# FFN weight table sums: six smaller pieces through a two-room term buffer with one semaphore per room, and layer-norm scratch moved into the ALiBi buffer

A Trainium2 kernel in raw Bass, reviewed for correctness before it was run.

## The reference

~~~python
import numpy as np
import jax
import jax.numpy as jnp
def _softmax(x, axis=-1):
    return jax.nn.softmax(x, axis=axis)
def _gelu(x):
    return jax.nn.gelu(x, approximate=True)
def _silu(x):
    return jax.nn.silu(x)
def _sigmoid(x):
    return jax.nn.sigmoid(x)
def _layernorm(x, axis=-1, eps=1e-05):
    m = jnp.mean(x, axis=axis, keepdims=True)
    v = jnp.var(x, axis=axis, keepdims=True)
    return (x - m) / jnp.sqrt(v + eps)
def _scatter_add(tgt, idx, src, axis=0):
    return tgt.at[idx].add(src)
def _segment_sum(src, seg, n):
    return jax.ops.segment_sum(src, seg, n)
kernel_name = 'mk_prb_d1_jaxref_r8_34a4c9'
def setup_inputs(seed: int=0):
    np.random.seed(seed)
    _w = jnp.asarray
    def _L0_attn_setup():
        import jax, jax.numpy as jnp
        import numpy as np
        NUM_HEADS = 16
        HEAD_SIZE = 128
        def _alibi_mask(seq_len: int, num_heads: int) -> jnp.ndarray:
            if num_heads <= 8:
                slopes = jnp.asarray([1.0 / 2.0 ** i for i in range(num_heads)], dtype=jnp.float32)
            else:
                slopes = jnp.asarray([1.0 / 2.0 ** (i / 2.0) for i in range(num_heads)], dtype=jnp.float32)
            i = jnp.arange(seq_len)[:, None]
            j = jnp.arange(seq_len)[None, :]
            base = jnp.where(j <= i, -(i - j).astype(jnp.float32), -jnp.inf)
            return slopes[:, None, None] * base
        key = jax.random.key(seed)
        ks = jax.random.split(key, 5)
        H = 256
        s = 0.02
        return {'x': jax.random.normal(ks[0], (2, 256, H), dtype=jnp.float32), 'qkv_w': jax.random.normal(ks[1], (H, 3 * NUM_HEADS * HEAD_SIZE), dtype=jnp.float32) * s, 'qkv_b': jax.random.normal(ks[2], (3 * NUM_HEADS * HEAD_SIZE,), dtype=jnp.float32) * s, 'out_w': jax.random.normal(ks[3], (NUM_HEADS * HEAD_SIZE, H), dtype=jnp.float32) * s, 'out_b': jax.random.normal(ks[4], (H,), dtype=jnp.float32) * s}
    _L0_attn_in = _L0_attn_setup()
    def _L0_ffn_setup():
        import jax, jax.numpy as jnp
        import numpy as np
        HIDDEN = 256
        INTER = 688
        LUT_SIZE = 16
        def _ghost_linear(x, idx, lut):
            w = lut[idx]
            return jnp.einsum('bsh,oh->bso', x, w)
        key = jax.random.key(seed)
        k_x, k_lut, k_g, k_u, k_d = jax.random.split(key, 5)
        x = jax.random.normal(k_x, (2, 512, HIDDEN), dtype=jnp.float32)
        lut = jax.random.normal(k_lut, (LUT_SIZE,), dtype=jnp.float32) * 0.02
        gate_idx = jax.random.randint(k_g, (INTER, HIDDEN), 0, LUT_SIZE, dtype=jnp.int32)
        up_idx = jax.random.randint(k_u, (INTER, HIDDEN), 0, LUT_SIZE, dtype=jnp.int32)
        down_idx = jax.random.randint(k_d, (HIDDEN, INTER), 0, LUT_SIZE, dtype=jnp.int32)
        return {'x': x, 'lut': lut, 'gate_idx': gate_idx, 'up_idx': up_idx, 'down_idx': down_idx}
    _L0_ffn_in = _L0_ffn_setup()
    _d = {'L0_attn_x': _L0_attn_in['x'], 'L0_attn_qkv_w': _L0_attn_in['qkv_w'], 'L0_attn_qkv_b': _L0_attn_in['qkv_b'], 'L0_attn_out_w': _L0_attn_in['out_w'], 'L0_attn_out_b': _L0_attn_in['out_b'], 'L0_ffn_lut': _L0_ffn_in['lut'], 'L0_ffn_gate_idx': _L0_ffn_in['gate_idx'], 'L0_ffn_up_idx': _L0_ffn_in['up_idx'], 'L0_ffn_down_idx': _L0_ffn_in['down_idx']}
    _x0 = _d['L0_attn_x']
    _d['L0_attn_x'] = jax.random.normal(jax.random.fold_in(jax.random.key(seed), 1), (1, 1024, 256), dtype=_x0.dtype)
    del _x0
    return _d
def reference(L0_attn_x, L0_attn_qkv_w, L0_attn_qkv_b, L0_attn_out_w, L0_attn_out_b, L0_ffn_lut, L0_ffn_gate_idx, L0_ffn_up_idx, L0_ffn_down_idx):
    def _L0_attn_ref(x, qkv_w, qkv_b, out_w, out_b):
        import jax, jax.numpy as jnp
        import numpy as np
        NUM_HEADS = 16
        HEAD_SIZE = 128
        def _alibi_mask(seq_len: int, num_heads: int) -> jnp.ndarray:
            if num_heads <= 8:
                slopes = jnp.asarray([1.0 / 2.0 ** i for i in range(num_heads)], dtype=jnp.float32)
            else:
                slopes = jnp.asarray([1.0 / 2.0 ** (i / 2.0) for i in range(num_heads)], dtype=jnp.float32)
            i = jnp.arange(seq_len)[:, None]
            j = jnp.arange(seq_len)[None, :]
            base = jnp.where(j <= i, -(i - j).astype(jnp.float32), -jnp.inf)
            return slopes[:, None, None] * base
        b, s, h = x.shape
        qkv = x @ qkv_w + qkv_b
        q, k, v = jnp.split(qkv, 3, axis=-1)
        def to_heads(t):
            return t.reshape(b, s, NUM_HEADS, HEAD_SIZE).transpose(0, 2, 1, 3)
        q, k, v = (to_heads(q), to_heads(k), to_heads(v))
        scores = jnp.einsum('bhid,bhjd->bhij', q, k) + _alibi_mask(s, NUM_HEADS)[None]
        attn = jax.nn.softmax(scores, axis=-1)
        ctx = jnp.einsum('bhij,bhjd->bhid', attn, v)
        ctx = ctx.transpose(0, 2, 1, 3).reshape(b, s, NUM_HEADS * HEAD_SIZE)
        return ctx @ out_w + out_b
    def _L0_ffn_ref(x, lut, gate_idx, up_idx, down_idx):
        import jax, jax.numpy as jnp
        import numpy as np
        HIDDEN = 256
        INTER = 688
        LUT_SIZE = 16
        def _ghost_linear(x, idx, lut):
            w = lut[idx]
            return jnp.einsum('bsh,oh->bso', x, w)
        gate = _ghost_linear(x, gate_idx, lut)
        up = _ghost_linear(x, up_idx, lut)
        h = jax.nn.silu(gate) * up
        return _ghost_linear(h, down_idx, lut)
    x = L0_attn_x
    xn = _layernorm(x, axis=-1)
    x = x + _L0_attn_ref(xn, L0_attn_qkv_w, L0_attn_qkv_b, L0_attn_out_w, L0_attn_out_b) + _L0_ffn_ref(xn, L0_ffn_lut, L0_ffn_gate_idx, L0_ffn_up_idx, L0_ffn_down_idx)
    return x
_drawn_inputs = setup_inputs
def setup_inputs(seed=0):
    import zlib
    import numpy as np
    out = dict(_drawn_inputs(seed))
    spreads = {}
    factors = {'L0_attn_qkv_b': 2.88, 'L0_attn_out_b': 2.934}
    for name, (base, spread) in spreads.items():
        noise = np.random.default_rng([zlib.crc32(name.encode()), seed]).standard_normal(out[name].shape)
        drawn = base * np.exp(spread * noise) if base else spread * noise
        out[name] = jnp.asarray(drawn.astype(out[name].dtype))
    for name, factor in factors.items():
        out[name] = (out[name] * factor).astype(out[name].dtype)
    return out
~~~

## The kernel before

This version passed the check below.

Parts that the change does not touch are left out, as marked.

~~~python
from contextlib import ExitStack
import concourse.bass as bass
from concourse import mybir
ALU = mybir.AluOpType
ACT = mybir.ActivationFunctionType
F32 = mybir.dt.float32
F32R = mybir.dt.float32r
I32 = mybir.dt.int32
U8 = mybir.dt.uint8
P = 128
S, HID, HEADS, D = 1024, 256, 16, 128
INTER, LUT = 688, 16
EPS = 1e-5
KT = HID // P
NT = S // P
HALF = 512
PAIRS = HEADS // 2
FT = -(-INTER // P)
MASKED = -1.0e38
X_LOADS = slice(0, 2), slice(2, 4), slice(4, NT)
LN_STEPS = 6
WARM_UP = 22
QK_W_AT = 6
V_W_AT = 2
O_W_AT = 7
ALIBI_AT = 3
TERM_AT = (0, 2, 4, 6)
SUM_AT = (1, 3, 5, 7)
LAG = 3
QT = 4
LAST_HEAD = HEADS - 1
GROUPS = [1] * QT + [2] * (NT - QT)
SLOT_W = [(i + 5) * P for i in range(4)]
SLOT_AT = [sum(SLOT_W[:i]) for i in range(4)]
B32 = 32
QUADS = P // B32
BAND_TIGHT = 3 * B32
BAND = QT * P + 3 * BAND_TIGHT + P
PT_TIGHT = 384
PT_UPPER = 3 * PT_TIGHT + HALF
PT_COLS = PT_UPPER + QUADS * BAND
MOVES = QUADS * QUADS
CHUNKS = 4
REST = INTER - (FT - 1) * P
UP_AT = -(-REST // 32) * 32
PIECE = 4 * P
DOWN_AT = (FT - 1) * PIECE + KT * P
WF = DOWN_AT + FT * HID
PIECES = -(-WF // PIECE)
TERMS = 4
LUT_PIECE = WF // TERMS
def pt_at(j):
    return j * PT_TIGHT
def first_tile(j):
    return min(max(0, j - QT), 2)
FIRST, STEADY, LAST = "first", "steady", "last"
UNITS = {
    FIRST: [
        (("q1", -1), ("k1", 1), ("v0", 2), ("nk0", 3), ("v1", 3), ("nq0", 4), ("v2", 5), ("v3", 6)),
        (("q1", 0), ("k1", 1), ("nk0", 2), ("_pv0", 2), ("nq0", 4), ("_pv1-", 7), ("_pv1", 7), ("pv0", 7)),
    ],
    STEADY: [
        (("q1", 0), ("k1", 1), ("nk0", 2), ("_out0", 3), ("nq0", 4), ("_out1", 5), ("_pv1-", 7), ("_pv1", 7),
# ... lines 64 to 66 left out
    ],
    LAST: [
        (("q1", 0), ("k1", 1), ("nk0", 2), ("_out0", 3), ("nq0", 4), ("_out1", 5), ("_pv1-", 7), ("_pv1", 7),
         ("v0", 7), ("v1", 7)),
# ... lines 71 to 74 left out
TAIL = (("turn", 4), ("turn", 5), ("gate_up", 0), ("out", 0), ("out", 1), ("turn", 6), ("gate_up", 1),
# ... lines 76 to 80 left out
def is_split(name):
    return "out" not in name
def counted(kind, only):
    return [(p, name) for p in range(2) for name, _ in units_of(kind, p) if only(name)]
def number(n, kind, p, name, only=lambda name: True):
    here = counted(kind, only).index((p, name)) + 1
    per = len(counted(STEADY, only))
    return n * per + 2 + here - (0 if kind == FIRST else per - len(counted(FIRST, only)))
def last_of(n, kind, p, *names):
    names = [name for name, _ in units_of(kind, p) if name in names]
# ... lines 91 to 94 left out
def bank_of(kind, p, name):
    return (number(0 if kind == FIRST else 2, kind, p, name) - 1) % 2
def block_ffn(nc, x, w_qk, w_v, w_o, b_qkv, b_out, lut, idx, out):
    with ExitStack() as ctx:
        def sb(name, shape, dt=F32):
            return ctx.enter_context(nc.sbuf_tensor(name, shape, dt))
        def sem(name):
            return ctx.enter_context(nc.semaphore(name))
# ... lines 103 to 108 left out
        p_t = [sb(f"p_t_{s}", [P, PT_COLS], F32R) for s in ("hi", "lo")]
        ctx_t = [sb(f"ctx_t_{s}", [P, 2, S], F32R) for s in ("hi", "lo")]
        qk_raw = sb("qk_raw", [P, KT, 2 * D])
        qk_w = [sb(f"qk_w_{s}", [P, 2, KT, 2 * D], F32R) for s in ("hi", "lo")]
        v_raw = sb("v_raw", [P, KT, 2 * D])
        v_w = [sb(f"v_w_{s}", [P, KT, 2 * D], F32R) for s in ("hi", "lo")]
        o_raw = sb("o_raw", [P, 2, HID])
        o_w = [sb(f"o_w_{s}", [P, 2, HID], F32R) for s in ("hi", "lo")]
        blocks = sb("blocks", [P, QUADS * BAND])
        alibi = sb("alibi", [P, 2, S])
        codes = sb("codes", [P, WF], U8)
        w_ffn = sb("w_ffn", [P, WF])
        term = sb("term", [P, LUT_PIECE])
        ident = sb("ident", [P, P])
        bias = sb("bias", [P, HEADS, 3])
        bias_now = sb("bias_now", [P, 2, 3])
        table = sb("table", [P, LUT])
        entry = sb("entry", [P, LUT])
        pad = sb("pad", [P, 4 * NT + 5])
        neg_max = sb("neg_max", [P, 2 * NT])
        row_sum = sb("row_sum", [P, 2 * NT])
        inv_sum = sb("inv_sum", [P, 2 * NT])
        stats = sb("stats", [P, NT, 6])
        moments = sb("moments", [P, NT, 2])
        ln = sb("ln", [P, 3, NT])
        eps = sb("eps", [P, 1])
        ps_s = ctx.enter_context(nc.psum_tensor("ps_s", [P, 2, S], F32))
        ps_t = ctx.enter_context(nc.psum_tensor("ps_t", [P, 2, HALF], F32))
        ps_u = ctx.enter_context(nc.psum_tensor("ps_u", [P, 2, HALF], F32))
        x_landed = [sem(f"x{load}_landed") for load in range(len(X_LOADS))]
        bias_landed, small_landed = sem("bias_landed"), sem("small_landed")
        idx_landed, qk_landed = sem("idx_landed"), sem("qk_landed")
        v_landed, o_landed, stored = sem("v_landed"), sem("o_landed"), sem("stored")
        xn_turned, scores_done, p_turned = sem("xn_turned"), sem("scores_done"), sem("p_turned")
        unit_done, gate_up_done, down_done = sem("unit_done"), sem("gate_up_done"), sem("down_done")
        root_done, xn_hi, exp_done, p_hi = sem("root_done"), sem("xn_hi"), sem("exp_done"), sem("p_hi")
        unit_hi, qk_w_hi, v_w_hi, o_w_hi = sem("unit_hi"), sem("qk_w_hi"), sem("v_w_hi"), sem("o_w_hi")
        ffn_w_hi, silu_done, h_hi_done = sem("ffn_w_hi"), sem("silu_done"), sem("h_hi_done")
        ln_step, xn_ready, xn_lo = sem("ln_step"), sem("xn_ready"), sem("xn_lo")
        bias_ready = sem("bias_ready")
        cleared, codes_ready, alibi_ready = sem("cleared"), sem("codes_ready"), sem("alibi_ready")
        scores_masked, inv_ready, p_lo = sem("scores_masked"), sem("inv_ready"), sem("p_lo")
        blocks_turned, blocks_moved = sem("blocks_turned"), sem("blocks_moved")
        upper_normed, upper_hi, upper_lo = sem("upper_normed"), sem("upper_hi"), sem("upper_lo")
        unit_used, term_ready = sem("unit_used"), sem("term_ready")
        h_ready, h_lo_done, out_ready = sem("h_ready"), sem("h_lo_done"), sem("out_ready")
        h_padded = sem("h_padded")
        based = sem("based")
        iota_done, made, normed, term_added = sem("iota_done"), sem("made"), sem("normed"), sem("term_added")
        qk_w_lo, v_w_lo, o_w_lo, ffn_w_lo = sem("qk_w_lo"), sem("v_w_lo"), sem("o_w_lo"), sem("ffn_w_lo")
        block = ctx.enter_context(nc.Block())
        xn = work[:, 0:NT * HID].rearrange("p (t h) -> p t h", t=NT)
        def slot(i, width=None):
            at = SLOT_AT[i % 4]
            return work[:, at:at + (width or (i + 1) * P)]
        def turned(i, g):
            return range(4 * g, min(4 * g + 4, i + 1))
        def p_rows(part, i, g):
            js, iq = turned(i, g), i % QT
            if i < QT:
                at = pt_at(0) + iq * P
                return p_t[part][:, at:at + len(js) * PT_TIGHT].rearrange("p (j q) -> p j q", q=PT_TIGHT)[:, :, 0:P]
            off, step = (min(iq, 2) * P, PT_TIGHT) if g else (iq * P, HALF)
            at = PT_UPPER + g * QT * HALF + iq * P - off
            rows = p_t[part][:, at:at + len(js) * step].rearrange("p (j q) -> p j q", q=step)
            return rows[:, :, off:off + P]
        def band_rows(bands, iq, g, count):
            bands = bands.rearrange("p (a x) -> p a x", x=BAND)
            step = BAND_TIGHT if g else P
            off = min(iq * B32, 2 * B32) if g else iq * B32
            at = g * QT * P + iq * B32 - off
            rows = bands[:, :, at:at + count * step].rearrange("p a (j y) -> p a j y", y=step)
            return rows[:, :, :, off:off + B32]
        def chunk_rows(part, chunk):
            bands = p_t[part][:, PT_UPPER:].rearrange("p (a x) -> p a x", x=BAND)
            if chunk < 2:
                return bands[:, :, chunk * 2 * P:(chunk + 1) * 2 * P]
            at = QT * P
            if chunk == 2:
                return bands[:, :, at:at + BAND_TIGHT + P]
            at += 2 * BAND_TIGHT + first_tile(6) * B32
# ... lines 190 to 213 left out
        def unit_bias(p, name):
            if "pv" not in name and "v" in name:
                return None
            which = 2 if "pv" in name else int("k" in name)
            return bias_now[:, parity_of(p, name), which:which + 1]
        def column(tensor, n, p):
            if isinstance(n, int):
                return tensor[:, 2 * n + p:2 * n + p + 1]
            return tensor[:, bass.ds(2 * n + p, 1)]
        def ffn_w(part, at, width):
            piece, in_piece = at // PIECE, at % PIECE
            if piece < 2:
                in_piece += piece * PIECE
                return k_all[part][:, 0, in_piece:in_piece + width]
            if piece < 4:
                return qk_w[part][:, piece - 2, :, :].rearrange("p a b -> p (a b)")[:, in_piece:in_piece + width]
            in_piece += (piece - 4) * PIECE
            return p_t[part][:, in_piece:in_piece + width]
        def piece_of(piece):
            return piece * PIECE, min(PIECE, WF - piece * PIECE)
        def rows_of(u):
            return slice(0, P if u % FT < FT - 1 else UP_AT)
        def h_tile(part, u):
            at = (u % 4) * HALF
            if u < 2:
                return q_all[part][:, at:at + HALF]
            if u < 4:
                return k_all[part][:, 1, at - S:at - S + HALF]
            room = (v[part][:, :, :], ctx_t[part][:, :, :])[u // 4 - 1]
            return room.rearrange("p a b -> p (a b)")[:, at:at + HALF]
        def silu_tile(u):
            return term[:, (u % 2) * HALF:(u % 2 + 1) * HALF]
        def h_raw(u):
            return alibi[:, 0, (u % 2) * HALF:(u % 2 + 1) * HALF]
        def all_pairs(engine, pair):
            pair(0, FIRST)
            with engine.Fori(1, PAIRS - 1) as n:
                pair(n, STEADY)
            pair(PAIRS - 1, LAST)
        @block.sync
        def _(sp):
            x_t = x.rearrange("(t p) h -> p t h", p=P)
            for load, tiles in enumerate(X_LOADS):
                sp.dma_start(acc[:, tiles, :], x_t[:, tiles, :]).then_inc(x_landed[load], 16)
            sp.dma_start(qk_raw[:, :, :], w_qk[0]).then_inc(qk_landed, 16)
            sp.dma_start(bias[:, :, :], b_qkv).then_inc(bias_landed, 16)
            sp.dma_start(v_raw[:, :, :], w_v[0]).then_inc(v_landed, 16)
            sp.dma_start(table[:, :], lut.partition_broadcast(P)).then_inc(small_landed, 16)
            sp.dma_start(term[:, 0:HID], b_out.partition_broadcast(P)).then_inc(small_landed, 16)
            sp.dma_start(w_ffn[:, :].bitcast(I32), idx).then_inc(idx_landed, 16)
            sp.dma_start(o_raw[:, :, :], w_o[0]).then_inc(o_landed, 16)
            for h in (1, 2):
# ... lines 266 to 271 left out
            def move(n, p):
                sp.wait_ge(blocks_turned, n * (2 * QT) + p * QT + QT)
                if not (isinstance(n, int) and n == 0 and p == 0):
                    kind = FIRST if isinstance(n, int) and n == 0 else STEADY
                    sp.wait_ge(unit_done, number(n, kind, p, "_pv1"))
                for a in range(QUADS):
# ... lines 278 to 307 left out
        def _(pe):
# ... lines 309 to 364 left out
            def unit(n, kind, p, name):
# ... lines 366 to 381 left out
                elif "pv1" in name:
                    if p == 1:
                        pe.wait_ge(unit_used, number(n, kind, 0 if kind == FIRST else 1, "v3"))
                    for chunk in ((0, 1) if begin else (2, 3)):
                        pe.wait_ge(upper_lo, n * (2 * CHUNKS) + (p - 1) * CHUNKS + chunk + 1)
                        upper_context(bank, parity_of(p, name), (2 * chunk, 2 * chunk + 1))
                elif "v" in name:
# ... lines 389 to 419 left out
            def turn(n, p, i):
                if i < QT:
                    pe.wait_ge(normed, n * (2 * QT) + p * QT + i + 1)
                else:
                    pe.wait_ge(upper_normed, LAST_HEAD * QT + i - QT + 1)
# ... lines 425 to 439 left out
            def keep_warm():
                for _ in range(WARM_UP):
                    pe.transpose(ps_t[:, 0, 0:P], ident[:, :], ident[:, :])
            pe.wait_ge(made, 3)
            keep_warm()
            turn_x(0)
# ... lines 446 to 463 left out
            def gate_up(u):
# ... lines 465 to 467 left out
                if u < 2:
                    pe.wait_ge(scores_masked, HEADS * NT - 1 + u)
                else:
                    pe.wait_ge(h_ready, u - 1)
# ... lines 472 to 516 left out
        def _(act):
# ... lines 518 to 521 left out
            def xn_hi_of(c, kks=range(KT)):
                for kk in kks:
                    act.wait_ge(xn_turned, KT * c + kk + 1)
                    act.activation(xn_t[0][:, kk, c * HALF:(c + 1) * HALF],
                                   ps_s[:, kk, c * HALF:(c + 1) * HALF], ACT.Copy).then_inc(xn_hi, 1)
            act.wait_ge(made, 1)
            act.activation(pad[:, 4 * NT:4 * NT + 1], eps[:, :], ACT.Sqrt)
            root(0)
# ... lines 530 to 552 left out
            def exp(n, p, i):
                act.wait_ge(scores_masked, tile_no(n, p, i) + 1)
                col = p * NT + i
                act.activation(slot(i), slot(i), ACT.Exp, bias=neg_max[:, col:col + 1], scale=-1.0,
                               accum_out=row_sum[:, col:col + 1]).then_inc(exp_done, 1)
            def p_hi_of(n, p, i):
                for g in range(GROUPS[i]):
                    act.wait_ge(p_turned, turn_no(n, p, i, g))
                    act.activation(p_rows(0, i, g), turned_rows(i, g), ACT.Copy).then_inc(p_hi, 1)
            def norm(n, p, i):
                act.wait_ge(inv_ready, tile_no(n, p, i) + 1)
                col = p * NT + i
                act.activation(slot(i), slot(i), ACT.Copy,
                               scale=inv_sum[:, col:col + 1]).then_inc(upper_normed, 1)
            def upper_hi_of(n, p, chunk):
                act.wait_ge(blocks_moved, n * (32 * MOVES) + (p - 1) * (16 * MOVES) + 16 * MOVES)
                act.activation(chunk_rows(0, chunk), chunk_rows(1, chunk).bitcast(F32),
                               ACT.Copy).then_inc(upper_hi, 1)
            act.wait_ge(cleared, 1)
            def pair(n, kind):
                for p in range(2):
                    for i in range(NT):
# ... lines 575 to 585 left out
                        if i < NT - 1:
                            exp(n, p, i)
                            if i > QT:
                                norm(n, p, i - 1)
                        if i in (4, 5) and not (kind == FIRST and p == 0):
                            for chunk in (0, 1) if i == 4 else (2, 3):
                                upper_hi_of(n, p, chunk)
                        if i == QK_W_AT and kind != LAST:
                            act.wait_ge(qk_landed, n * 32 + (p + 3) * 16)
                            act.wait_ge(unit_done, last_of(n, kind, p, "q1", "k1"))
                            act.activation(qk_w[0][:, p, :, :], qk_raw[:, :, :], ACT.Copy).then_inc(qk_w_hi, 1)
                        if i == V_W_AT and p == 0 and kind != FIRST:
                            act.wait_ge(v_landed, n * 16 + 16)
                            act.activation(v_w[0][:, :, :], v_raw[:, :, :], ACT.Copy).then_inc(v_w_hi, 1)
                        if i == O_W_AT and p == 1:
                            act.wait_ge(o_landed, n * 16 + 16)
                            if kind != FIRST:
                                act.wait_ge(unit_done, number(n, kind, 1, "_out3"))
                            act.activation(o_w[0][:, :, :], o_raw[:, :, :], ACT.Copy).then_inc(o_w_hi, 1)
                        if 3 <= i < 7 and kind == LAST and p == 1:
                            ffn_w_hi_of(i - 3)
            def ffn_w_hi_of(piece):
                at, width = piece_of(piece)
                reached = -(-(at + width) // LUT_PIECE)
                act.wait_ge(term_added, 16 * ((HEADS - 2) * TERMS + reached))
                act.activation(ffn_w(0, at, width), w_ffn[:, at:at + width],
                               ACT.Copy).then_inc(ffn_w_hi, 1)
            all_pairs(act, pair)
            def silu_of(u):
                act.wait_ge(gate_up_done, u + 1)
                if u < 2:
                    act.wait_ge(term_added, 16 * ((HEADS - 1) * TERMS))
                else:
                    act.wait_ge(h_ready, u - 1)
                rows = rows_of(u)
                act.activation(silu_tile(u)[rows, :], ps_s[rows, u % 2, 0:HALF], ACT.Silu).then_inc(silu_done, 1)
            def h_hi_of(u):
                rows = rows_of(u)
                act.wait_ge(h_ready, u + 1)
                act.activation(h_tile(0, u)[rows, :], h_raw(u)[rows, :], ACT.Copy).then_inc(h_hi_done, 1)
            act.activation(pad[:, 4 * NT:4 * NT + 1], eps[:, :], ACT.Silu)
            units = number(PAIRS - 1, LAST, 1, "pv0")
            for what, no in TAIL:
                if what == "turn":
                    p_hi_of(PAIRS - 1, 1, no)
                elif what == "gate_up":
                    silu_of(no)
                    if no > 0:
                        h_hi_of(no - 1)
                    if 3 <= no < PIECES - 3:
                        ffn_w_hi_of(no + 3)
                else:
                    units += 1
                    if what == "pv":
                        hi_of(PAIRS, 0, "_pv1", (units - 1) % 2, units)
                        ffn_w_hi_of(4)
                        ffn_w_hi_of(5)
            h_hi_of(2 * FT - 1)
        @block.vector
        def _(dve):
            def statistics(c):
                tiles, at = range(4 * c, 4 * c + 4), slice(4 * c, 4 * c + 4)
                root, inv, aux = ln[:, 0, at], ln[:, 1, at], ln[:, 2, at]
                for t in tiles:
                    for load, loaded in enumerate(X_LOADS):
# ... lines 651 to 664 left out
                dve.wait_ge(ln_step, LN_STEPS * c + 4)
                dve.scalar_tensor_tensor(aux, moments[:, at, 1], EPS, aux, ALU.add, ALU.mult).then_inc(ln_step, 1)
                dve.wait_ge(ln_step, LN_STEPS * c + 5)
                dve.scalar_tensor_tensor(inv, aux, 1.5, inv, ALU.add, ALU.mult).then_inc(ln_step, 1)
                dve.wait_ge(ln_step, LN_STEPS * c + 6)
            def normalise(c):
# ... lines 671 to 684 left out
            def lo_of(n, p, name, bank, no):
# ... lines 686 to 690 left out
                else:
                    dve.scalar_tensor_tensor(unit_place(1, p, name), ps_u[:, bank, :], b, hi,
                                             ALU.add, ALU.subtract).then_inc(unit_used, 1)
            def copy_bias(n, p, parity, which):
                at = slice(2 * n + p, 2 * n + p + 1) if isinstance(n, int) else bass.ds(2 * n + p, 1)
# ... lines 696 to 700 left out
            copy_bias(0, 0, 0, (0, 1, 2)).then_inc(bias_ready, 1)
            dve.wait_ge(made, 4)
            dve.tensor_scalar(alibi[:, 1, :], alibi[:, 0, :], 2.0 ** -0.5, None, ALU.mult).then_inc(alibi_ready, 2)
            zero = pt_at(3) + 2 * P
            for part in range(2):
# ... lines 706 to 712 left out
            def mask(n, kind, p, i):
# ... lines 714 to 716 left out
                if i >= QT:
                    dve.wait_ge(p_turned, turn_no(n, p, i - QT))
                elif not (kind == FIRST and p == 0):
                    dve.wait_ge(blocks_turned, n * (2 * QT) + (p - 1) * QT + i + 1)
                width, col = (i + 1) * P, p * NT + i
                dve.memset(pad[:, col:col + 1], 0.0)
                banks, per = banks_of(i)
                made_of = ps_s[:, i % 2, :].rearrange("p (b c) -> p b c", c=HALF)[:, 0:banks, 0:per]
                dve.tensor_tensor_reduce(slot(i).rearrange("p (b c) -> p b c", b=banks), made_of,
                                         alibi[:, p, S - width:S].rearrange("p (b c) -> p b c", b=banks),
                                         -1.0, 3.0e38, ALU.add, ALU.min,
                                         neg_max[:, col:col + 1]).then_inc(scores_masked, 1)
            def look_up(n, kind, p, part):
                piece = slice(part * LUT_PIECE, (part + 1) * LUT_PIECE)
                if kind == FIRST and p == 0:
                    dve.wait_ge(idx_landed, 16)
                    dve.wait_ge(made, 6)
                    dve.tensor_copy(codes[:, piece], w_ffn[:, piece].bitcast(I32)).then_inc(codes_ready, 1)
                    dve.wait_ge(codes_ready, part + 1)
                elif kind == FIRST and part == 0:
                    dve.wait_ge(based, NT)
                else:
                    dve.wait_ge(term_added, n * (32 * TERMS) + (p - 1) * (16 * TERMS) + 16 * part)
                target = w_ffn[:, piece] if kind == FIRST and p == 0 else term[:, :]
                if kind == FIRST and p == 0:
                    dve.wait_ge(small_landed, 32)
                dve.tensor_scalar(target, codes[:, piece], column(entry, n, p), column(table, n, p),
                                  ALU.is_equal, ALU.mult).then_inc(term_ready, 1)
            def invert(n, p, i):
                dve.wait_ge(exp_done, tile_no(n, p, i) + 1)
                col = (p * NT + i) % (2 * NT)
                dve.reciprocal(inv_sum[:, col:col + 1], row_sum[:, col:col + 1]).then_inc(inv_ready, 1)
            def turn_blocks(n, p, i):
                dve.wait_ge(upper_normed, n * (2 * QT) + p * QT + i - QT + 1)
                if i == QT and not (isinstance(n, int) and n == 0 and p == 0):
                    dve.wait_ge(blocks_moved, n * (32 * MOVES) + p * (16 * MOVES))
                for g, count in enumerate((QT, i - QT + 1)):
                    at = g * QT * P
                    to = band_rows(blocks[:, :], i - QT, g, count).rearrange("p a j c -> p j a c")
# ... lines 756 to 763 left out
            def add_out(c, bank, no):
                dve.wait_ge(unit_done, no)
                dve.wait_ge(unit_used, no - 1)
                dve.wait_ge(based, NT)
                rows = acc[:, 2 * c:2 * c + 2, :].rearrange("p t h -> p (t h)")
                dve.tensor_tensor(rows, ps_u[:, bank, :], rows, ALU.add).then_inc(unit_used, 1)
            def pair(n, kind):
                for p in range(2):
                    for i in range(NT):
                        last_head = kind == LAST and p == 1
                        mask(n, kind, p, i)
                        if i > 0:
                            invert(n, p, i - 1)
                        upper = not last_head
                        if i == QT + 2 and upper:
                            turn_blocks(n, p, QT)
                        if i == NT - 1:
                            if upper:
                                turn_blocks(n, p, QT + 1)
                            invert(n, p, i)
                            if upper:
                                turn_blocks(n, p, QT + 2)
                        if LAG <= i < LAG + QT:
                            p_lo_of(n, p, i - LAG)
                        if i == 1:
                            if not (kind == FIRST and p == 0):
                                last = copy_bias(n, p, p, (2,))
                            if not last_head:
                                last = copy_bias(n, p + 1, 1 - p, (0, 1))
                            last.then_inc(bias_ready, 1)
                        if i == 2:
                            dve.wait_ge(bias_ready, 2 * n + p + 2)
                        for name, step in units_of(kind, p):
                            if step != i:
                                continue
                            if is_split(name):
                                lo_of(n, p, name, bank_of(kind, p, name), number(n, kind, p, name, is_split))
                            else:
                                add_out(int(name[-1]), bank_of(kind, p, name), number(n, kind, p, name))
                            if "_pv1" in name and upper:
                                turn_blocks(n, p, NT - 1)
                        if i == NT - 1 and kind == FIRST and p == 0:
                            turn_blocks(n, p, NT - 1)
                        if i in TERM_AT:
                            look_up(n, kind, p, TERM_AT.index(i))
                        if i == ALIBI_AT and not last_head and not (kind == FIRST and p == 0):
                            dve.tensor_scalar(alibi[:, 1 - p, :], alibi[:, 1 - p, :], 0.5, None,
                                              ALU.mult).then_inc(alibi_ready, 1)
            all_pairs(dve, pair)
            def hidden(u):
                dve.wait_ge(silu_done, u + 1)
                if u >= 2:
                    dve.wait_ge(h_lo_done, u - 1)
                rows = rows_of(u)
                up = (ps_s[:, u % 2, HALF:2 * HALF] if u % FT < FT - 1
                      else ps_s[UP_AT:2 * UP_AT, u % 2, 0:HALF])
                dve.tensor_tensor(h_raw(u)[rows, :], up, silu_tile(u)[rows, :], ALU.mult).then_inc(h_ready, 1)
            def h_lo_of(u):
                rows = rows_of(u)
                dve.wait_ge(h_hi_done, u + 1)
                dve.tensor_tensor(h_tile(1, u)[rows, :], h_raw(u)[rows, :], h_tile(0, u)[rows, :].bitcast(F32),
                                  ALU.subtract).then_inc(h_lo_done, 1)
            units = number(PAIRS - 1, LAST, 1, "pv0")
            zero = PT_UPPER + QT * HALF + 3 * PT_TIGHT + 2 * P
            for part in range(2):
                last = dve.memset(p_t[part][:, zero:zero + P].bitcast(F32), 0.0)
            last.then_inc(cleared, 1)
            for what, no in TAIL:
                if what == "turn":
                    p_lo_of(PAIRS - 1, 1, no)
                elif what == "gate_up":
                    hidden(no)
                    if no > 0:
# ... lines 837 to 844 left out
            for t in range(NT):
                dve.wait_ge(down_done, t + 1)
                dve.wait_ge(unit_used, units)
                dve.tensor_tensor(acc[:, t, :], ps_t[:, t % 2, 0:HID], acc[:, t, :],
                                  ALU.add).then_inc(out_ready, 1)
        @block.gpsimd
        def _(pool):
            pool.memset(eps[:, :], EPS).then_inc(made, 1)
            pool.memset(ident[:, :], 0.0).then_inc(made, 1)
            pool.wait_ge(made, 2)
            pool.affine_select(out=ident[:, :], in_=ident[:, :], compare_op=ALU.not_equal, fill=1.0, base=0,
                               pattern=[[-1, P]], channel_multiplier=1).then_inc(made, 1)
            pool.iota(alibi[:, 0, :], pattern=[[1, S]], base=-(S - P), channel_multiplier=-1,
                      allow_small_or_imprecise_dtypes=True).then_inc(iota_done, 1)
            pool.wait_ge(iota_done, 1)
            pool.affine_select(out=alibi[:, 0, :], in_=alibi[:, 0, :], compare_op=ALU.is_ge, fill=MASKED,
                               base=S - P, pattern=[[-1, S]], channel_multiplier=1).then_inc(made, 1)
            pool.iota(entry[:, :], pattern=[[1, LUT]], base=0, channel_multiplier=0,
                      allow_small_or_imprecise_dtypes=True).then_inc(made, 1)
            def qk_lo(no, parity):
                pool.wait_ge(qk_w_hi, no)
                pool.tensor_tensor(qk_w[1][:, parity, :, :], qk_raw[:, :, :], qk_w[0][:, parity, :, :].bitcast(F32),
                                   ALU.subtract).then_inc(qk_w_lo, 1)
            def v_lo(no):
                pool.wait_ge(v_w_hi, no)
                pool.tensor_tensor(v_w[1][:, :, :], v_raw[:, :, :], v_w[0][:, :, :].bitcast(F32),
                                   ALU.subtract).then_inc(v_w_lo, 1)
            pool.memset(blocks[:, :], 0.0).then_inc(made, 1)
            qk_lo(1, 0)
            qk_lo(2, 1)
            v_lo(1)
            pool.wait_ge(xn_ready, NT)
            pool.wait_ge(small_landed, 32)
            def norm(n, p, i):
                pool.wait_ge(inv_ready, tile_no(n, p, i) + 1)
                col = (p * NT + i) % (2 * NT)
                pool.tensor_tensor(pad[:, 2 * NT + col:2 * NT + col + 1], entry[:, 0:1], entry[:, 0:1], ALU.add)
                pool.tensor_scalar(slot(i % NT), slot(i % NT), inv_sum[:, col:col + 1], 1.0, ALU.mult,
                                   ALU.mult).then_inc(normed, 1)
            def add_term(n, p, part):
                pool.wait_ge(term_ready, n * (2 * TERMS) + p * TERMS + part + 1)
                pool.tensor_tensor(pad[:, 4 * NT + 1 + part:4 * NT + 2 + part], entry[:, 0:1], entry[:, 0:1], ALU.add)
                pool.dma_start(w_ffn[:, part * LUT_PIECE:(part + 1) * LUT_PIECE], term[:, :],
                               accum_op=ALU.add).then_inc(term_added, 16)
            def upper_lo_of(n, p, chunk):
                pool.wait_ge(upper_hi, n * (2 * CHUNKS) + (p - 1) * CHUNKS + chunk + 1)
                rows = chunk_rows(1, chunk)
                pool.tensor_tensor(rows, rows.bitcast(F32), chunk_rows(0, chunk).bitcast(F32),
                                   ALU.subtract).then_inc(upper_lo, 1)
            def pair(n, kind):
                for p in range(2):
                    for i in range(NT):
                        if 1 <= i <= QT:
                            norm(n, p, i - 1)
                        if i in SUM_AT and not (kind == FIRST and p == 0):
                            add_term(n, p, SUM_AT.index(i))
                        if i in (4, 5) and not (kind == FIRST and p == 0):
                            for chunk in (0, 1) if i == 4 else (2, 3):
                                upper_lo_of(n, p, chunk)
                        if i == QK_W_AT and kind != LAST:
                            qk_lo(2 * n + p + 3, p)
                        if i == V_W_AT and p == 0 and kind != FIRST:
                            v_lo(n + 1)
                        if i == O_W_AT and p == 1:
                            pool.wait_ge(o_w_hi, n + 1)
                            pool.tensor_tensor(o_w[1][:, :, :], o_raw[:, :, :], o_w[0][:, :, :].bitcast(F32),
                                               ALU.subtract).then_inc(o_w_lo, 1)
                        if kind == FIRST and p == 0:
                            pool.tensor_tensor(acc[:, i, :], acc[:, i, :], term[:, 0:HID],
                                               ALU.add).then_inc(based, 1)
                        if 3 <= i < 7 and kind == LAST and p == 1:
                            ffn_lo(i - 3)
            def ffn_lo(piece):
                at, width = piece_of(piece)
                pool.wait_ge(ffn_w_hi, piece + 1)
                pool.tensor_tensor(ffn_w(1, at, width), w_ffn[:, at:at + width],
                                   ffn_w(0, at, width).bitcast(F32), ALU.subtract).then_inc(ffn_w_lo, 1)
            all_pairs(pool, pair)
            for piece in range(4, PIECES):
                ffn_lo(piece)
            pool.wait_ge(unit_used, number(PAIRS - 1, LAST, 1, "pv0") + sum(what in ("pv", "out") for what, _ in TAIL))
            pool.wait_ge(ffn_w_lo, PIECES)
            for u in (FT - 1, 2 * FT - 1):
                for part in range(2):
                    pool.memset(h_tile(part, u)[UP_AT:, :].bitcast(F32), 0.0).then_inc(h_padded, 1)
def kernel(**inputs):
# ... lines 931 to 933 left out
    def heads(w, per):
        return w.reshape(KT, P, HEADS // per, per * D).transpose(2, 1, 0, 3)
    w = np.asarray(inputs["L0_attn_qkv_w"]).reshape(HID, 3, HEADS * D)
    w_qk = np.concatenate([heads(w[:, 0], 1), heads(w[:, 1], 1)], axis=3)
    w_v = heads(w[:, 2], 2)
    w_o = np.asarray(inputs["L0_attn_out_w"]).reshape(PAIRS, 2, D, HID).transpose(0, 2, 1, 3)
    b_qkv = np.asarray(inputs["L0_attn_qkv_b"]).reshape(3, HEADS, D).transpose(2, 1, 0)
    whole = (FT - 1) * P
    idx = np.full((P, WF), LUT, np.int32)
    tiles = idx[:, :DOWN_AT - KT * P].reshape(P, FT - 1, 2, KT, P)
    rest = idx[:, DOWN_AT - KT * P:DOWN_AT].reshape(P, KT, P)
# ... lines 945 to 959 left out
    args = [nc.dram_tensor(name, a.shape, mybir.dt.from_np(a.dtype), kind="ExternalInput").ap()
            for name, a in arrays.items()]
    out = nc.dram_tensor("out", (S, HID), F32, kind="ExternalOutput").ap()
# ... lines 963 to 966 left out
~~~

## The change

The FFN weights are built one table entry per head: the vector engine makes a term, and a gpsimd accumulate DMA adds it into `w_ffn`. The change cuts each head's work into six pieces instead of four and gives `term` two rooms, so one room can be filled while the other is still being added. Each room has its own completion semaphore, and the look-ups, adds and last-head weight splits are rescheduled to match. To pay for the larger `term`, the layer-norm scratch (`stats`, `moments`, `ln`) becomes views of `alibi[:, 1, :]`, which is not filled until later.

~~~diff
--- before.py
+++ after.py
@@ -23,10 +23,11 @@
 QK_W_AT = 6
 V_W_AT = 2
 O_W_AT = 7
 ALIBI_AT = 3
-TERM_AT = (0, 2, 4, 6)
-SUM_AT = (1, 3, 5, 7)
+TERM_AT = {1: 0, 3: 1, 4: 2, 6: 3, NT: 4, 7: 5}
+ADD_AT = {1: 0, 3: 1, 5: 3, 6: 4, 7: 5}
+ROOMS = 2
 LAG = 3
 QT = 4
 LAST_HEAD = HEADS - 1
 GROUPS = [1] * QT + [2] * (NT - QT)
@@ -46,10 +47,11 @@
 PIECE = 4 * P
 DOWN_AT = (FT - 1) * PIECE + KT * P
 WF = DOWN_AT + FT * HID
 PIECES = -(-WF // PIECE)
-TERMS = 4
-LUT_PIECE = WF // TERMS
+TERMS = 6
+LUT_PIECE = -(-WF // TERMS)
+PER_ROOM = TERMS // ROOMS
 def pt_at(j):
     return j * PT_TIGHT
 def first_tile(j):
     return min(max(0, j - QT), 2)
@@ -117,21 +119,18 @@
         blocks = sb("blocks", [P, QUADS * BAND])
         alibi = sb("alibi", [P, 2, S])
         codes = sb("codes", [P, WF], U8)
         w_ffn = sb("w_ffn", [P, WF])
-        term = sb("term", [P, LUT_PIECE])
+        term = sb("term", [P, ROOMS * LUT_PIECE])
         ident = sb("ident", [P, P])
         bias = sb("bias", [P, HEADS, 3])
         bias_now = sb("bias_now", [P, 2, 3])
         table = sb("table", [P, LUT])
         entry = sb("entry", [P, LUT])
-        pad = sb("pad", [P, 4 * NT + 5])
+        pad = sb("pad", [P, 4 * NT + 1 + TERMS])
         neg_max = sb("neg_max", [P, 2 * NT])
         row_sum = sb("row_sum", [P, 2 * NT])
         inv_sum = sb("inv_sum", [P, 2 * NT])
-        stats = sb("stats", [P, NT, 6])
-        moments = sb("moments", [P, NT, 2])
-        ln = sb("ln", [P, 3, NT])
         eps = sb("eps", [P, 1])
         ps_s = ctx.enter_context(nc.psum_tensor("ps_s", [P, 2, S], F32))
         ps_t = ctx.enter_context(nc.psum_tensor("ps_t", [P, 2, HALF], F32))
         ps_u = ctx.enter_context(nc.psum_tensor("ps_u", [P, 2, HALF], F32))
@@ -153,12 +152,16 @@
         unit_used, term_ready = sem("unit_used"), sem("term_ready")
         h_ready, h_lo_done, out_ready = sem("h_ready"), sem("h_lo_done"), sem("out_ready")
         h_padded = sem("h_padded")
         based = sem("based")
-        iota_done, made, normed, term_added = sem("iota_done"), sem("made"), sem("normed"), sem("term_added")
+        iota_done, made, normed = sem("iota_done"), sem("made"), sem("normed")
+        term_added = [sem(f"term_{room}_added") for room in range(ROOMS)]
         qk_w_lo, v_w_lo, o_w_lo, ffn_w_lo = sem("qk_w_lo"), sem("v_w_lo"), sem("o_w_lo"), sem("ffn_w_lo")
         block = ctx.enter_context(nc.Block())
         xn = work[:, 0:NT * HID].rearrange("p (t h) -> p t h", t=NT)
+        stats = alibi[:, 1, 0:NT * 6].rearrange("p (t s) -> p t s", t=NT)
+        moments = alibi[:, 1, NT * 6:NT * 8].rearrange("p (t s) -> p t s", t=NT)
+        ln = alibi[:, 1, NT * 8:NT * 11].rearrange("p (s t) -> p s t", s=3)
         def slot(i, width=None):
             at = SLOT_AT[i % 4]
             return work[:, at:at + (width or (i + 1) * P)]
         def turned(i, g):
@@ -244,8 +247,16 @@
         def silu_tile(u):
             return term[:, (u % 2) * HALF:(u % 2 + 1) * HALF]
         def h_raw(u):
             return alibi[:, 0, (u % 2) * HALF:(u % 2 + 1) * HALF]
+        def part_of(part):
+            return slice(part * LUT_PIECE, min((part + 1) * LUT_PIECE, WF))
+        def room_of_term(part):
+            at = (part % ROOMS) * LUT_PIECE
+            return term[:, at:at + part_of(part).stop - part_of(part).start]
+        def wait_last_terms(engine, reached):
+            for room in range(ROOMS):
+                engine.wait_ge(term_added[room], 16 * ((HEADS - 2) * PER_ROOM + -(-(reached - room) // ROOMS)))
         def all_pairs(engine, pair):
             pair(0, FIRST)
             with engine.Fori(1, PAIRS - 1) as n:
                 pair(n, STEADY)
@@ -601,21 +612,22 @@
                             act.wait_ge(o_landed, n * 16 + 16)
                             if kind != FIRST:
                                 act.wait_ge(unit_done, number(n, kind, 1, "_out3"))
                             act.activation(o_w[0][:, :, :], o_raw[:, :, :], ACT.Copy).then_inc(o_w_hi, 1)
-                        if 3 <= i < 7 and kind == LAST and p == 1:
-                            ffn_w_hi_of(i - 3)
+                        if i >= 5 and kind == LAST and p == 1:
+                            for piece in ((0,), (1,), (2, 3))[i - 5]:
+                                ffn_w_hi_of(piece)
             def ffn_w_hi_of(piece):
                 at, width = piece_of(piece)
                 reached = -(-(at + width) // LUT_PIECE)
-                act.wait_ge(term_added, 16 * ((HEADS - 2) * TERMS + reached))
+                wait_last_terms(act, reached)
                 act.activation(ffn_w(0, at, width), w_ffn[:, at:at + width],
                                ACT.Copy).then_inc(ffn_w_hi, 1)
             all_pairs(act, pair)
             def silu_of(u):
                 act.wait_ge(gate_up_done, u + 1)
                 if u < 2:
-                    act.wait_ge(term_added, 16 * ((HEADS - 1) * TERMS))
+                    wait_last_terms(act, TERMS)
                 else:
                     act.wait_ge(h_ready, u - 1)
                 rows = rows_of(u)
                 act.activation(silu_tile(u)[rows, :], ps_s[rows, u % 2, 0:HALF], ACT.Silu).then_inc(silu_done, 1)
@@ -726,22 +738,23 @@
                                          alibi[:, p, S - width:S].rearrange("p (b c) -> p b c", b=banks),
                                          -1.0, 3.0e38, ALU.add, ALU.min,
                                          neg_max[:, col:col + 1]).then_inc(scores_masked, 1)
             def look_up(n, kind, p, part):
-                piece = slice(part * LUT_PIECE, (part + 1) * LUT_PIECE)
                 if kind == FIRST and p == 0:
                     dve.wait_ge(idx_landed, 16)
                     dve.wait_ge(made, 6)
-                    dve.tensor_copy(codes[:, piece], w_ffn[:, piece].bitcast(I32)).then_inc(codes_ready, 1)
+                    dve.tensor_copy(codes[:, part_of(part)], w_ffn[:, part_of(part)].bitcast(I32)
+                                    ).then_inc(codes_ready, 1)
                     dve.wait_ge(codes_ready, part + 1)
-                elif kind == FIRST and part == 0:
-                    dve.wait_ge(based, NT)
+                    dve.wait_ge(small_landed, 32)
+                elif kind == FIRST and part < ROOMS:
+                    if part == 0:
+                        dve.wait_ge(based, NT)
                 else:
-                    dve.wait_ge(term_added, n * (32 * TERMS) + (p - 1) * (16 * TERMS) + 16 * part)
-                target = w_ffn[:, piece] if kind == FIRST and p == 0 else term[:, :]
-                if kind == FIRST and p == 0:
-                    dve.wait_ge(small_landed, 32)
-                dve.tensor_scalar(target, codes[:, piece], column(entry, n, p), column(table, n, p),
+                    dve.wait_ge(term_added[part % ROOMS],
+                                n * (32 * PER_ROOM) + (p - 1) * (16 * PER_ROOM) + 16 * (part // ROOMS))
+                target = w_ffn[:, part_of(part)] if kind == FIRST and p == 0 else room_of_term(part)
+                dve.tensor_scalar(target, codes[:, part_of(part)], column(entry, n, p), column(table, n, p),
                                   ALU.is_equal, ALU.mult).then_inc(term_ready, 1)
             def invert(n, p, i):
                 dve.wait_ge(exp_done, tile_no(n, p, i) + 1)
                 col = (p * NT + i) % (2 * NT)
@@ -780,8 +793,9 @@
                         if i == NT - 1:
                             if upper:
                                 turn_blocks(n, p, QT + 1)
                             invert(n, p, i)
+                            look_up(n, kind, p, TERM_AT[NT])
                             if upper:
                                 turn_blocks(n, p, QT + 2)
                         if LAG <= i < LAG + QT:
                             p_lo_of(n, p, i - LAG)
@@ -804,9 +818,9 @@
                                 turn_blocks(n, p, NT - 1)
                         if i == NT - 1 and kind == FIRST and p == 0:
                             turn_blocks(n, p, NT - 1)
                         if i in TERM_AT:
-                            look_up(n, kind, p, TERM_AT.index(i))
+                            look_up(n, kind, p, TERM_AT[i])
                         if i == ALIBI_AT and not last_head and not (kind == FIRST and p == 0):
                             dve.tensor_scalar(alibi[:, 1 - p, :], alibi[:, 1 - p, :], 0.5, None,
                                               ALU.mult).then_inc(alibi_ready, 1)
             all_pairs(dve, pair)
@@ -882,11 +896,12 @@
                 pool.tensor_scalar(slot(i % NT), slot(i % NT), inv_sum[:, col:col + 1], 1.0, ALU.mult,
                                    ALU.mult).then_inc(normed, 1)
             def add_term(n, p, part):
                 pool.wait_ge(term_ready, n * (2 * TERMS) + p * TERMS + part + 1)
-                pool.tensor_tensor(pad[:, 4 * NT + 1 + part:4 * NT + 2 + part], entry[:, 0:1], entry[:, 0:1], ALU.add)
-                pool.dma_start(w_ffn[:, part * LUT_PIECE:(part + 1) * LUT_PIECE], term[:, :],
-                               accum_op=ALU.add).then_inc(term_added, 16)
+                col = 4 * NT + 1 + part
+                pool.tensor_tensor(pad[:, col:col + 1], entry[:, 0:1], entry[:, 0:1], ALU.add)
+                pool.dma_start(w_ffn[:, part_of(part)], room_of_term(part),
+                               accum_op=ALU.add).then_inc(term_added[part % ROOMS], 16)
             def upper_lo_of(n, p, chunk):
                 pool.wait_ge(upper_hi, n * (2 * CHUNKS) + (p - 1) * CHUNKS + chunk + 1)
                 rows = chunk_rows(1, chunk)
                 pool.tensor_tensor(rows, rows.bitcast(F32), chunk_rows(0, chunk).bitcast(F32),
@@ -895,13 +910,15 @@
                 for p in range(2):
                     for i in range(NT):
                         if 1 <= i <= QT:
                             norm(n, p, i - 1)
-                        if i in SUM_AT and not (kind == FIRST and p == 0):
-                            add_term(n, p, SUM_AT.index(i))
                         if i in (4, 5) and not (kind == FIRST and p == 0):
                             for chunk in (0, 1) if i == 4 else (2, 3):
                                 upper_lo_of(n, p, chunk)
+                                if chunk == 0:
+                                    add_term(n, p, 2)
+                        if i in ADD_AT and not (kind == FIRST and p == 0):
+                            add_term(n, p, ADD_AT[i])
                         if i == QK_W_AT and kind != LAST:
                             qk_lo(2 * n + p + 3, p)
                         if i == V_W_AT and p == 0 and kind != FIRST:
                             v_lo(n + 1)
@@ -911,10 +928,11 @@
                                                ALU.subtract).then_inc(o_w_lo, 1)
                         if kind == FIRST and p == 0:
                             pool.tensor_tensor(acc[:, i, :], acc[:, i, :], term[:, 0:HID],
                                                ALU.add).then_inc(based, 1)
-                        if 3 <= i < 7 and kind == LAST and p == 1:
-                            ffn_lo(i - 3)
+                        if i >= 5 and kind == LAST and p == 1:
+                            for piece in ((0,), (1,), (2, 3))[i - 5]:
+                                ffn_lo(piece)
             def ffn_lo(piece):
                 at, width = piece_of(piece)
                 pool.wait_ge(ffn_w_hi, piece + 1)
                 pool.tensor_tensor(ffn_w(1, at, width), w_ffn[:, at:at + width],
~~~

## The check

The check is the build for the chip, then a run in the instruction-level simulator with its race detector on. The run must end, and the outputs must be finite and agree with the reference within bounds. The ways it can end:

A. it passes
B. a data race: two accesses to the same memory (SBUF, PSUM or DRAM) that nothing orders, a PSUM bank conflict among them
C. a semaphore race: a wait that different increments can meet, or an increment or clear that is not ordered with a wait and can change what the wait sees
D. deadlock or hang: instructions wait on each other for ever, whether the build finds the cycle, the simulator stops, or the run times out
E. NaN or inf turns up in an output or on the way
F. wrong values: finite, but they differ from the reference by more than the check allows
G. a read of memory that was never written or still holds another tile's data, or an access out of bounds
H. the build refuses the kernel: no space, an operand or instruction that the hardware rules do not allow, or a check of the builder such as low-precision accumulation
I. the chip stops the program with an error

## The review, before the run

Sizes. `WF` is 4352, so `LUT_PIECE` is 726 and six pieces reach 4356. `part_of` clips part 5 to 3630..4352, which is 722 columns. `room_of_term` takes the same length, so no unwritten column of `term` is read. `pad` has 39 columns and the largest index used is 33+5 = 38. `silu_tile` needs 1024 of the 1452 `term` columns.

Order of parts. The vector engine runs parts 0, 1, 2, 3 at i = 1, 3, 4, 6. At i = 7 it runs part 4 after `invert`, then part 5 at the end. Gpsimd adds 0 and 1 at i = 1 and 3, part 2 between chunks 0 and 1 at i = 4, then 3, 4, 5 at i = 5, 6, 7. Both are ascending, so `n * (2 * TERMS) + p * TERMS + part + 1` names the right term.

Room reuse. Head h = 2n+p has (h-1)*3 earlier DMAs per room, plus part//2 in this head. The wait `n * (32 * PER_ROOM) + (p - 1) * (16 * PER_ROOM) + 16 * (part // ROOMS)` is exactly 16 times that. In head 1, parts 2 and 3 wait for 16, and parts 4 and 5 for 32. Each room therefore has one DMA in flight, and no partial increments from two DMAs mix. The same slice of `w_ffn` always uses the same room, so its accumulates are ordered through the vector wait and `term_ready`. DMAs in flight together touch disjoint slices.

First use. Part 0 of head 1 waits `based` for `NT`, because gpsimd still reads `term[:, 0:HID]`. Room 1 starts at column 726, outside the bias load, so part 1 needs no wait.

Last head. `wait_last_terms` gives 16*(42 + ceil((reached-room)/2)). Pieces 0 to 8 have reached = 1, 2, 3, 3, 4, 5, 5, 6, 6, which covers every column read. `silu_of(0)` and `silu_of(1)` wait for 720 in both rooms before overwriting `term`. The destinations in `k_all` and `qk_w` are now written later than before, so those reuse hazards only loosen.

Deadlock. Gpsimd at i = 5 waits for vector i = 6, and at i = 6 for vector i = 7. The vector work before those look-ups needs `normed` for tiles 0 to 3 (gpsimd i ≤ 4) and DMAs of parts 1 and 2 (gpsimd i ≤ 4). `upper_lo` chunk 1 now follows `look_up` part 2 at vector i = 4, which needs early scores, turns and units, and the DMA of part 0 (gpsimd i = 1). The PE consumes that chunk in `_pv1-`, listed after `nq0`. `qk_lo` and the `o_w` split slip behind vector i = 7, but their results are used in the next head or later. ACT and gpsimd list pieces 0 to 3 at the same steps, and ACT's waits there need only parts 0 to 2. No cycle appears.

Scratch in `alibi[:, 1, :]`. The views use columns 0:48, 48:64 and 64:88. Gpsimd's iota and select touch only `alibi[:, 0, :]`. `statistics` ends with a wait for its sixth `ln_step`, which settles earlier scratch writes, and ACT's root must be consumed inside that chain. The later fill `dve.tensor_scalar(alibi[:, 1, :], alibi[:, 0, :], ...)` overwrites `ln` and `moments` after `normalise` has read them.

This deserves the least trust. The reads and the write are on one in-order engine, but the code elsewhere guards such a pair with its own semaphore (`h_lo_done` in `hidden`). The lines that would order it here are not shown. If second-half `xn_lo` work stands before the fill, its wait on `xn_hi` leads back through the PE turn to `xn_ready`, which closes it.

Space. Summing the visible tensors and the implied hidden ones gives about 212,600 bytes per partition. The Trainium skill page on SBUF leaves about 208 KiB (212,992) after the descriptor scratch. It fits narrowly, and coarse allocation padding could break it.

Numerics. Terms are added per head in the same order, so values do not change.

A 0.70, B 0.10, C 0.02, D 0.06, E 0.01, F 0.03, G 0.01, H 0.06, I 0.01

Forecast: A

## The result

The version failed with a data race.

~~~text
RaceCondition: Single-core race (core 0)
WRITE(alibi) without proper synchronization with prior op READ(alibi) which is DVE instruction #31, but this WRITE is only synchronized with DVE instructions through #29.
Prior Instruction I-2624 : DVE TensorScalarPtr out=[dt.float32@work_set+1024:[[3328, 128], [1, 256]]] in=[dt.float32@acc_set+1024:[[2048, 128], [1, 256]], dt.float32@alibi_set+1080:[[2048, 128], [1, 1]], dt.float32@alibi_set+1100:[[2048, 128], [1, 1]]] op0=AluOpType.subtract reverse0=False op1=AluOpType.mult reverse1=False apply_transpose=False is_tensor_scalar_addr=False is_scalar_tensor_tensor=False is_tensor_tensor_scan=False negate_second_output=False  update:S[xn_ready]++1
Current Instruction I-2633 : DVE TensorScalarPtr out=[dt.float32@alibi_set+1024:[[2048, 128], [1, 1024]]] in=[dt.float32@alibi_set:[[2048, 128], [1, 1024]], 0.7071067811865476] op0=AluOpType.mult reverse0=False op1=AluOpType.bypass reverse1=False apply_transpose=False is_tensor_scalar_addr=False is_scalar_tensor_tensor=False is_tensor_tensor_scan=False negate_second_output=False  update:S[alibi_ready]+=2
~~~

## The repair

A later version passed the same check. Against the failing version:

~~~diff
--- before.py
+++ after.py
@@ -706,18 +706,19 @@
             def copy_bias(n, p, parity, which):
                 at = slice(2 * n + p, 2 * n + p + 1) if isinstance(n, int) else bass.ds(2 * n + p, 1)
                 for one in which:
                     last = dve.tensor_copy(bias_now[:, parity, one:one + 1],
                                            bias[:, at, one:one + 1].rearrange("p a b -> p (a b)"))
                 return last
             dve.wait_ge(bias_landed, 16)
             copy_bias(0, 0, 0, (0, 1, 2)).then_inc(bias_ready, 1)
             dve.wait_ge(made, 4)
+            dve.wait_ge(xn_ready, NT)
             dve.tensor_scalar(alibi[:, 1, :], alibi[:, 0, :], 2.0 ** -0.5, None, ALU.mult).then_inc(alibi_ready, 2)
             zero = pt_at(3) + 2 * P
             for part in range(2):
                 last = dve.memset(p_t[part][:, zero:zero + P].bitcast(F32), 0.0)
             last.then_inc(cleared, 1)
             dve.wait_ge(bias_ready, 1)
             lo_of(0, 0, "q0", 0, 1)
             xn_lo_of(1)
             lo_of(0, 0, "k0", 1, 2)
~~~

## Why

The change turned the layer-norm scratch into views of `alibi[:, 1, :]`. It did not add a wait before the instruction that fills that half with ALiBi values.

The offsets in the message identify both sides. One `alibi` row is 2 x 1024 = 2048 elements, so offset 1024 is the start of `alibi[:, 1, :]`. The prior read takes two per-partition scalars, at 1080 and 1100.

Offset 1080 is column 56. `moments` starts at `NT * 6` = 48 with two values per tile, so column 56 is the first value of tile 4.

Offset 1100 is column 76. `ln` starts at `NT * 8` = 64 with eight columns per row, so column 76 is row 1, tile 4. That row is `inv`, from `root, inv, aux = ln[:, 0, at], ln[:, 1, at], ln[:, 2, at]`. The input `acc_set+1024` is also tile 4, at 256 columns per tile.

The read is therefore the normalisation of tile 4: subtract the first moment, multiply by `inv`. It increments `xn_ready`.

The write is `dve.tensor_scalar(alibi[:, 1, :], alibi[:, 0, :], 2.0 ** -0.5, None, ALU.mult)`, over all 1024 columns. Both run on the vector engine, read first. The detector does not take program order on this engine as completion. It wants a wait that follows from the read having finished.

The waits just before the fill do not give that. `dve.wait_ge(bias_landed, 16)` is met by the bias DMA. `dve.wait_ge(made, 4)` is met by the first four gpsimd instructions that raise `made`, which stand before gpsimd's own `pool.wait_ge(xn_ready, NT)`. The `ln_step` waits that end `statistics` cover the chain that produces `inv`, not the later instructions that consume it. Hence the message: the write is ordered only through vector instruction #29, and the read is #31.

Before the change, `stats`, `moments` and `ln` were separate tensors. The same fill then overwrote nothing that normalisation reads, and it needed no such wait.

The repair adds one line before the fill, `dve.wait_ge(xn_ready, NT)`. The message shows that the reading instruction itself increments `xn_ready`, by one. `NT` is 8, one per tile, the same count gpsimd already waits for. When the wait passes, all eight normalisations have completed, and so have their reads of `moments` and `ln`.

This is a real ordering on the readers' completion, so it cures the hazard rather than hiding it. The increments come from earlier vector instructions, so the wait cannot block itself, and the repaired version ran to its end.

Nothing else differs between the failing and the passing version. The six pieces, the two rooms of `term`, the per-room semaphores, the new gpsimd order and the `pad` size all stand in the version that passed. None of them caused this failure.

The evidence does not settle what instructions #29 and #30 are. Nor does it say whether tiles 5 to 7 would have been reported too, since only one race is printed. They read the same half of `alibi` later on the same engine, so they probably stood open as well.

## On a chip

Harm on a chip looks unlikely but is not excluded. The printed code puts three `copy_bias` copies between the normalisations and the fill, and the Trainium skill page "VectorE: DVE Perf Modes" says the next op waits for the pipe to empty, but also that an op that is not held starts earlier. Between two vector instructions that page measures stale data for a read after a write, not for a write after a read, so no run shown decides it.

## The review in hindsight

The review found the exact pair and called it the place of least trust, then chose A with B at 0.10. What went wrong is the weight given to "If second-half `xn_lo` work stands before the fill, its wait on `xn_hi` leads back through the PE turn to `xn_ready`, which closes it." The conditional was not wrong in itself, but nothing printed showed that its condition held. The repair's context prints `xn_lo_of(1)` after the fill.

What was printed pointed the other way. The wait directly above the fill is `dve.wait_ge(made, 4)`, and gpsimd raises `made`. The version before had no overlap between fill and scratch, so it had no reason to carry a wait for the pair. The diff creates the overlap and adds no wait on the vector engine near the fill.

The review also noted that the kernel guards same-engine reuse with its own semaphores, as in `hidden` with `h_lo_done`. That is a sign that this check does not accept engine order alone.

The counts for the term rooms, the part order and the deadlock walk raised no false alarm, and the repaired version passed with all of that code unchanged.

## What to carry to other kernels

When scratch is folded into another buffer to save space, list the last reader of each scratch value on each engine and the first writer of the host buffer. Then find the wait that joins them. A pair that needed no ordering as separate tensors needs one now, even when both sides run on one in-order engine such as the vector engine, because there this race detector asks for a wait on the reader's completion or an explicit drain. A wait on the semaphore that produced the scratch does not cover the instruction that consumes it; check that some wait before the write follows from the completion of every consumer.
